# A change to a kernel

A Trainium2 kernel in raw Bass. Each change is traced through the code before it is run; then its result is given, and at the end why.

## The inputs

From the reference program:

~~~python
kernel_name = 'mk_xattn_ffn_d2_seqx_r4_0e161b'
~~~

The reference program's inputs, by name, type and shape:

~~~text
x: float32 [16, 128, 256]
ctx_1024: float32 [16, 128, 256]
mask_Bx1x1xS2_ik0: int32 [16, 1, 1, 128]
L0_xattn_Wq: float32 [256, 256]
L0_xattn_bq: float32 [256]
L0_xattn_Wk: float32 [256, 256]
L0_xattn_bk: float32 [256]
L0_xattn_Wv: float32 [256, 256]
L0_xattn_bv: float32 [256]
L0_xattn_gamma: float32 [256]
L0_xattn_beta: float32 [256]
L0_ffn_Wr: float32 [8, 256]
L0_ffn_br: float32 [8]
L0_ffn_Wl1: float32 [8, 256, 1024]
L0_ffn_bl1: float32 [8, 1024]
L0_ffn_Wl2: float32 [8, 512, 256]
L0_ffn_bl2: float32 [8, 256]
L0_ffn_biases_N: float32 [8]
L1_xattn_Wq: float32 [256, 1024]
L1_xattn_Wk: float32 [256, 1024]
L1_xattn_Wv: float32 [256, 1024]
L1_xattn_Wk_ip: float32 [256, 1024]
L1_xattn_Wv_ip: float32 [256, 1024]
L1_xattn_Wk_ap: float32 [256, 1024]
L1_xattn_Wv_ap: float32 [256, 1024]
L1_xattn_Wo: float32 [1024, 256]
L1_xattn_bo: float32 [256]
L1_xattn_rel_k: float32 [33, 64]
L1_xattn_rel_v: float32 [33, 64]
L1_xattn_alpha: float32 []
L1_xattn_beta: float32 []
L1_ffn_w1: float32 [1024, 256]
L1_ffn_conv_w: float32 [1024, 1, 3]
L1_ffn_conv_b: float32 [1024]
L1_ffn_w2: float32 [256, 1024]
~~~

## The kernel

This version passes the check below. Parts that the changes do not touch are left out, as marked.

~~~python
from contextlib import ExitStack
import numpy as np
import concourse.bass as bass
from concourse import mybir
F32 = mybir.dt.float32
BF16 = mybir.dt.bfloat16
I32 = mybir.dt.int32
U32 = mybir.dt.uint32
ALU = mybir.AluOpType
ACT = mybir.ActivationFunctionType
X = mybir.AxisListType.X
P = 128
NB = 16
D = 256
KD = D // P
NH = 16
DH0 = D // NH
STRIP = 32
HPT = P // STRIP
# ... lines 20 to 23 left out
EPS = 1e-5
TEXT, IMG = 77, 16
# ... lines 26 to 32 left out
N_TILES = (NB * P * TOPK + NE * (P - 1)) // P
class Link:
    def __init__(self, eng, sem, per):
        self.eng, self.sem, self.per, self.n, self.base = eng, sem, per, 0, 0
    def begin(self, b):
        self.base, self.n = b * self.per, 0
    def add(self, ins):
        ins.then_inc(self.sem, 1)
        self.n += 1
        assert self.n <= self.per, self.n
        return self.base + self.n
    def wait(self, count):
        apart(self.eng, self.sem, count)
    def __call__(self, ins):
        self.wait(self.add(ins))
    def end(self):
        assert self.n == self.per, (self.n, self.per)
def since(eng, sem, count):
    if isinstance(count, int) and count <= 0:
        return
    eng.wait_ge(sem, count)
def apart(eng, sem, count):
    if not isinstance(count, int):
        count = eng.to_reg(count)
        eng.wait_ge(sem, 1)
    since(eng, sem, count)
def constants():
    c = {}
# ... lines 61 to 66 stand in the diff
    e = np.arange(NE, dtype=np.float32)
    c["expert"] = np.tile(e, (P, 1))
    c["list"] = np.tile(e * ROWS_E, (P, 1))
    c["sizes"] = np.tile(np.arange(NB, dtype=np.float32) * P, (P, 1))
    c["upto"] = np.tile((e[None, :] <= e[:, None]).astype(np.float32).reshape(1, -1), (P, 1))
    c["tiles"] = np.tile(np.arange(N_TILES, dtype=np.float32), (P, 1))
    i, j = np.arange(P)[:, None], np.arange(TEXT)[None, :]
    c["behind_band"] = (j - i >= MAXREL).astype(np.float32)
# ... lines 75 to 82 left out
def layer0(nc, t, shared):
    with ExitStack() as ctx:
        early, used = shared["early"], [0]
        def sb(name, shape, dt=F32):
            n = int(np.prod(shape[1:]))
            if dt != F32 or used[0] + n > early.shape[1]:
                return ctx.enter_context(nc.sbuf_tensor(name, shape, dt))
            a = early[:, used[0]:used[0] + n]
            used[0] += n
            if len(shape) == 3:
                a = a.rearrange("p (a b) -> p a b", a=shape[1])
            if len(shape) == 4:
                a = a.rearrange("p (a b c) -> p a b c", a=shape[1], b=shape[2])
            return a
        def ps(name, shape, dt=F32):
            return ctx.enter_context(nc.psum_tensor(name, shape, dt))
        def sem(name):
            shared["semaphores"].append(nc.alloc_semaphore(name=name))
            return shared["semaphores"][-1]
        const = shared["const"]
        def cst(name):
            a, z = CONST_AT[name]
            return const[:, a:z]
        ident, before, ones = cst("ident"), cst("before"), cst("ones")
# ... lines 107 to 119 left out
        x_in = [sb(f"a_x{p}", [P, D]) for p in range(2)]
        cT = [sb(f"a_cT{p}", [P, KD, P]) for p in range(2)]
        mask_in = [sb(f"a_mask{p}", [P, P], I32) for p in range(2)]
        x_res = [sb(f"a_xr{p}", [P, D]) for p in range(2)]
        c_res = [sb(f"a_cr{p}", [P, D]) for p in range(2)]
        keep = [sb(f"a_keep{p}", [P, P]) for p in range(2)]
        stat = sb("a_stat", [P, 3, 6])
        agg = sb("a_agg", [P, 3, 2])
        rstd = sb("a_rstd", [P, 3, 2])
        xn = [sb(f"a_xn{p}", [P, D]) for p in range(2)]
# ... lines 130 to 134 left out
        top = sb("a_top", [P, HPT, MT0])
# ... lines 136 to 167 left out
        S = [ps(f"a_S{j}", [P, MT0, P]) for j in range(HPT)]
        M = [ps(f"a_M{j}", [P, 512]) for j in range(2)]
        T = [ps(f"a_T{j}", [P, 512]) for j in range(2)]
# ... lines 171 to 181 left out
        g = {n: sem("a_" + n) for n in names.split()}
        s_sc = [sem(f"a_scatter{p}") for p in range(2)]
        s_pad = [sem(f"a_pad{k}") for k in range(2)]
        s_count = sem("a_count")
        l_norm, l_max, l_out, l_choose, l_list, l_fin = (sem("al_" + n) for n in "norm max out choose list final".split())
        l_norm2 = sem("al_norm2")
        l_pool = [sem(f"al_pool{k}") for k in range(3)]
# ... lines 189 to 211 left out
        def there(b):
            return not isinstance(b, int) or 0 <= b < NB
# ... lines 214 to 216 left out
        def pad(eng, first):
            eng.wait_ge(s_count, 1)
            for e in range(first, NE, 2):
                n = eng.value_load(count_i[0:1, e:e + 1], min_val=0, max_val=NB * P)
                eng.dma_start(t["lists"][bass.ds(n + e * ROWS_E, P)], zeros[:, :]).then_inc(s_pad[first], 16)
            eng.wait_ge(s_pad[first], 16 * NE // 2)
        @block.sync
        def _(sp):
# ... lines 225 to 227 left out
            def load(b, p):
                since(sp, g["xn"], b - 1)
                since(sp, g["keep"], b - 1)
                sp.dma_start(x_in[p][:, :], rows_of(t["x"], b)).then_inc(s_in[p], 16)
                sp.dma_start(mask_in[p][:, :], t["mask"][bass.ds(b, 1)].rearrange("o s -> (o s)").partition_broadcast(P))\
                    .then_inc(s_in[p], 16)
# ... lines 234 to 236 left out
            def load_residual(b, p):
                since(sp, g["x1"], b - 1)
                sp.dma_start(x_res[p][:, :], rows_of(t["x"], b)).then_inc(s_res[p], 16)
# ... lines 240 to 265 left out
        def _(pool):
# ... lines 267 to 271 left out
            def inverse_std(link, eps, ready, done, b, k):
                apart(pool, ready, b + 1)
                link.begin(b)
                link(nc.gpsimd.tensor_scalar(rstd[:, k, 0:1], agg[:, k, 1:2], eps, None, ALU.add))
                nc.gpsimd.tensor_tensor(rstd[:, k, 1:2], rstd[:, k, 0:1], shared["mhalf"][:, :], ALU.pow).then_inc(done, 1)
            links = [Link(pool, l, 1) for l in l_pool]
            def std(n, b):
                eps, var, done = ((EPS, "var", "rstd"), (EPS0, "var1", "rstd1"), (EPS, "var2", "rstd2"))[n]
# ... lines 280 to 283 left out
                nc.gpsimd.tensor_tensor(x_res[p][:, :], x_res[p][:, :], beta[:, :], ALU.add).then_inc(g["res"], 1)
# ... lines 285 to 308 left out
        def _(act):
# ... lines 310 to 320 left out
            def queries(b, p):
                act.wait_ge(g["q_mm"], b + 1)
                since(act, g["s_mm"], b)
                for m in range(MT0):
                    ins = nc.scalar.activation(qT[:, m, :], M[0][:, m * P:(m + 1) * P], ACT.Identity,
                                               bias=bqs[:, m:m + 1], scale=SCALE0)
# ... lines 327 to 347 left out
            def exp_scores(b):
                act.wait_ge(g["score"], b + 1)
                nc.scalar.activation(escore[:, bass.ds(b, 1), :].rearrange("p o e -> p (o e)"), score[:, :], ACT.Exp,
                                     bias=negmax[:, 0:1]).then_inc(g["esc"], 1)
# ... lines 352 to 378 left out
        def _(pe):
            pe.wait_ge(s_const, 16)
            def transposes(b, p):
                pe.wait_ge(g["xn"], b + 1)
                since(pe, g["k_sb"], b)
                for c in range(KD):
                    ins = nc.tensor.transpose(M[1][:, c * P:(c + 1) * P], xn[p][:, c * P:(c + 1) * P], ident)
                ins.then_inc(g["t_mm"], 1)
# ... lines 387 to 491 left out
        def _(dve):
            dve.wait_ge(s_const, 16)
            norm, most, out, pick, place = (Link(dve, s, n) for s, n in
# ... lines 495 to 607 left out
            def list_counts(b):
                place.begin(b)
                dve.wait_ge(g["pos_mm"], b + 1)
                done = place.add(nc.vector.tensor_tensor(at_row[:, :], T[1][:, D + NE:D + 2 * NE], base[:, :], ALU.add))
# ... lines 612 to 635 left out
            def steps(b, i, p):
                front, ahead, behind, lists = there(b + 3), there(b + 1), there(b - 1), there(b - 2)
# ... lines 638 to 643 left out
                if front:
                    stats = norm_stats(b + 3, i + 1 + p, 1 - p)
# ... lines 646 to 701 left out
            fin(nc.vector.tensor_scalar(tt[:, :], cst("tiles"), last[:, 0:1], None, ALU.min))
# ... lines 703 to 713 left out
def experts(nc, t, shared):
    with ExitStack() as ctx:
        def sb(name, shape, dt=F32):
            return ctx.enter_context(nc.sbuf_tensor(name, shape, dt))
        def ps(name, shape, dt=F32):
            return ctx.enter_context(nc.psum_tensor(name, shape, dt))
        def sem(name):
            shared["semaphores"].append(nc.alloc_semaphore(name=name))
            return shared["semaphores"][-1]
        a, z = CONST_AT["ident"]
        ident = shared["const"][:, a:z]
        w1, w2, b1, b2 = (shared[n] for n in ("w1", "w2", "b1", "b2"))
# ... lines 726 to 741 left out
        Y = ps("b_Y", [P, D])
# ... lines 743 to 749 left out
        g = {n: sem("b_" + n) for n in names.split()}
# ... lines 751 to 760 left out
        def there(n):
            return not isinstance(n, int) or 0 <= n < N_TILES
        block = ctx.enter_context(nc.Block())
        @block.sync
        def _(sp):
            def load(n, p):
                at = tile_row[0:1, n:n + 1] if isinstance(n, int) else tile_row[0:1, bass.ds(n, 1)]
                row = sp.value_load(at, min_val=0, max_val=NE * ROWS_E - P)
                since(sp, g["rt_mm"], n - 1)
                sp.dma_start(rows[p][:, :], t["lists"][bass.ds(row, P)]).then_inc(s_in[p], 16)
# ... lines 771 to 783 left out
        def _(pool):
            nc.gpsimd.memset(zeros[:, :], 0.0).then_inc(s_zero, 1)
            def steps(n, i, p):
                pool.wait_ge(g["silu"], n + 1)
                pool.wait_ge(g["up"], n + 1)
                nc.gpsimd.tensor_tensor(up[p][:, :], up[p][:, :], gate[p][:, :], ALU.mult).then_inc(g["hid"], 1)
            by_tile(steps)(pool)
        @block.scalar
        def _(act):
            def rows_sb(n, i, p):
                act.wait_ge(g["rt_mm"], n + 1)
                since(act, g["u_mm"], n - 1)
                nc.scalar.activation(rowsT[p][:, :, :], RT[:, :, :], ACT.Copy).then_inc(g["rt_sb"], 1)
            def activate(n, p):
                act.wait_ge(g["gate"], n + 1)
                nc.scalar.activation(gate[p][:, :], gate[p][:, :], ACT.Silu).then_inc(g["silu"], 1)
# ... lines 800 to 803 left out
            def steps(n, i, p):
# ... lines 805 to 808 left out
                nc.scalar.activation(hidT[p][:, :, :], HT[:, :, :], ACT.Copy).then_inc(g["ht_sb"], 1)
# ... lines 810 to 813 left out
                if isinstance(n, int) and n == 3:
                    act.wait_ge(s_zero, 1)
                    for d in t["prob_rows"]:
                        act.dma_start(d, zeros[:, :].unsqueeze(1).to_broadcast([P, NH, BANDW])).then_inc(s_clear, 16)
# ... lines 818 to 823 left out
        def _(pe):
            pe.wait_ge(shared["s_experts"], shared["experts_ready"])
            def transposes(n, i, p):
                pe.wait_ge(s_in[p], 16 * (i + 1))
                since(pe, g["rt_sb"], n)
                for c in range(KD):
                    ins = nc.tensor.transpose(RT[:, c, :], rows[p][:, c * P:(c + 1) * P], ident)
                ins.then_inc(g["rt_mm"], 1)
# ... lines 832 to 847 left out
            def steps(n, i, p):
# ... lines 849 to 865 left out
                ins.then_inc(g["y_mm"], 1)
            by_tile(steps)(pe)
        @block.vector
        def _(dve):
            dve.wait_ge(shared["s_experts"], shared["experts_ready"])
            def combine():
                lk = Link(dve, l_combine, 8)
# ... lines 873 to 885 left out
                lk.end()
            def hidden(n, i, p):
                e = expert_of(dve, n)
                dve.wait_ge(g["g_mm"], n + 1)
                since(dve, g["hid"], n - 1)
                bias = b1[:, bass.ds(e, 1), :].rearrange("p o n -> p (o n)")
                nc.vector.tensor_tensor(gate[p][:, :], G[p][:, :], bias[:, 0:HE], ALU.add).then_inc(g["gate"], 1)
                dve.wait_ge(g["u_mm"], n + 1)
                since(dve, g["ht_mm"], n - 1)
                nc.vector.tensor_tensor(up[p][:, :], U[p][:, :], bias[:, HE:2 * HE], ALU.add).then_inc(g["up"], 1)
            hidden(0, 0, 0)
            combine()
            dve.wait_ge(s_b2, 16)
            def steps(n, i, p):
                if there(n + 1):
                    hidden(n + 1, i + p, 1 - p)
                e = expert_of(dve, n)
                dve.wait_ge(g["y_mm"], n + 1)
                since(dve, s_out[p], 16 * i)
                nc.vector.tensor_tensor(out[p][:, :], Y[:, :], b2[:, bass.ds(e, 1), :].rearrange("p o n -> p (o n)"), ALU.add)\
                    .then_inc(g["y_sb"], 1)
            by_tile(steps)(dve)
HID = 1024
# ... lines 909 to 914 stand in the diff
INNER = NH * DH1
MT1 = INNER // P
NREL = 2 * MAXREL + 1
NSTEP = NREL - 1
BH = P // NSTEP
BT = NH // BH
STREAMS = [(0, TEXT), (TEXT, TEXT + IMG), (TEXT + IMG, P)]
NS = len(STREAMS)
# ... lines 923 to 929 left out
SHORT = [(s, z - a) for s, (a, z) in enumerate(STREAMS) if s]
# ... lines 931 to 935 left out
TEXT_TILES = sum(s == 0 for s, _, _ in VALUE_TILES)
# ... lines 937 to 947 left out
class Turns:
    def __init__(self):
        self.n, self.bank = 0, 0
# ... lines 951 to 953 left out
    def begin(self, b, i, p):
        if not isinstance(b, int) or b == 2 * LOOP_END:
            self.n, self.bank = self.at(i, p), self.at(0, p) % 2
        else:
            assert b in (0, NB - 1) or (self.n == self.at(i, p) and self.bank == self.n % 2), (b, self.n)
    def next(self):
        n, k = self.n, self.bank
        self.n, self.bank = n + 1, 1 - k
        return n, k
def attention1(nc, t, shared):
    with ExitStack() as ctx:
        def sb(name, shape, dt=F32):
            return ctx.enter_context(nc.sbuf_tensor(name, shape, dt))
        def ps(name, shape, dt=F32):
            return ctx.enter_context(nc.psum_tensor(name, shape, dt))
        def sem(name):
            shared["semaphores"].append(nc.alloc_semaphore(name=name))
            return shared["semaphores"][-1]
        const = shared["const"]
        def cst(name):
            a, z = CONST_AT[name]
            return const[:, a:z]
        ident = cst("ident")
# ... lines 977 to 989 left out
        taps = sb("c_taps", [P, MH, 3])
# ... lines 991 to 994 left out
        two = range(2)
        wf, wunit = [weights[f"Wk{s}"].rearrange("p k n -> p (k n)") for s, _ in SHORT], shared["ffn_unit"]
        x_in = [sb(f"c_x{p}", [P, D]) for p in two]
# ... lines 998 to 1002 left out
        stat = [sb(f"c_stat{p}", [P, 6]) for p in two]
        agg = [sb(f"c_agg{p}", [P, 2]) for p in two]
        rstd = [sb(f"c_rstd{p}", [P, 2]) for p in two]
        xn = [sb(f"c_xn{p}", [P, D]) for p in two]
# ... lines 1007 to 1012 left out
        bias = [sb(f"c_bias{p}", [P, NH, TEXT]) for p in two]
# ... lines 1014 to 1023 left out
        top = sb("c_top", [P, NS, NH])
# ... lines 1025 to 1031 left out
        S = ps("c_S", [P, NH, P])
        T = [ps(f"c_T{k}", [P, 512]) for k in two]
# ... lines 1034 to 1065 left out
        g = {n: sem("c_" + n) for n in names.split()}
        l_front, l_sum, l_pool = (sem("cl_" + n) for n in "front sum pool".split())
# ... lines 1068 to 1072 left out
        def sheared(d, at, step, parts, width):
            part, head, _ = d.ap
# ... lines 1075 to 1085 left out
        def there(b):
            return not isinstance(b, int) or b < NB
# ... lines 1088 to 1091 left out
        def _(sp):
            def load(b, p):
                sp.dma_start(x_in[p][:, :], rows_of(t["x1"], b)).then_inc(s_in[p], 16)
# ... lines 1095 to 1101 left out
            def rel_in(b, i, p):
# ... lines 1103 to 1105 left out
                sp.dma_start(bias[p][:, :, :], sheared(rel_d[p], P - 1, -1, P, TEXT)).then_inc(s_relin[p], 16)
# ... lines 1107 to 1131 left out
            sp.dma_start(wf[0].rearrange("p (k n) -> p k n", k=KD), t["L1_w1T"].rearrange("(k p) n -> p k n", p=P)).then_inc(s_ffn, 16)
            sp.dma_start(wf[1].rearrange("p (k n) -> p k n", k=MH), t["L1_w2T"].rearrange("(k p) n -> p k n", p=P)).then_inc(s_ffn, 16)
# ... lines 1134 to 1172 left out
        def _(pool):
            lk = Link(pool, l_pool, 1)
# ... lines 1175 to 1180 left out
            def inverse_std(b, p):
                apart(pool, g["var"], b + 1)
                lk.begin(b)
                lk(nc.gpsimd.tensor_scalar(rstd[p][:, 0:1], agg[p][:, 1:2], EPS, None, ALU.add))
                nc.gpsimd.tensor_tensor(rstd[p][:, 1:2], rstd[p][:, 0:1], shared["mhalf"][:, :], ALU.pow).then_inc(g["rstd"], 1)
# ... lines 1186 to 1189 left out
            def normalise(b, p, h):
                hs = slice(h * HS, (h + 1) * HS)
                pool.wait_ge(g["share"], 2 * b + h + 1)
                for s, (a, z) in enumerate(STREAMS):
                    ins = nc.gpsimd.tensor_tensor(soft[p][:, hs, a:z], soft[p][:, hs, a:z],
                                                  share[:, s, hs].unsqueeze(2).to_broadcast([P, HS, z - a]), ALU.mult)
                ins.then_inc(g["soft"], 1)
            def tails(b, p):
                pool.wait_ge(g["soft"], 2 * b + 2)
                since(pool, g["bandv"], b)
                nc.gpsimd.tensor_tensor(far[:, :, :], soft[p][:, :, 0:TEXT],
                                        cst("behind_band").unsqueeze(1).to_broadcast([P, NH, TEXT]), ALU.mult).then_inc(g["tails"], 1)
            for p in two:
                gather(p, p)
            for h in two:
                nc.gpsimd.memset(relw[h][:, :, 0:REL_LO + 1], 0.0).then_inc(s_clear, 1)
            for n in "kv":
                nc.gpsimd.memset(steps_of[n][:, :], 0.0).then_inc(s_clear, 1)
            inverse_std(0, 0)
            gather(2, 0)
            inverse_std(1, 1)
# ... lines 1211 to 1217 stand in the diff
                if there(b + 2):
                    inverse_std(b + 2, p)
                if there(b + 3):
                    gather(b + 3, 1 - p)
                for h in range(2):
                    normalise(b, p, h)
                tails(b, p)
# ... lines 1225 to 1228 left out
        def _(act):
            turns = Turns()
            def empty(dst, view, **kw):
                n, k = turns.next()
                act.wait_ge(g["filled"], n + 1)
                nc.scalar.activation(dst, view(T[k]), ACT.Copy, **kw).then_inc(g["emptied"], 1)
            def parts(m):
                return lambda bank: bank[:, :].rearrange("p (m n) -> p m n", m=m)
            def projected(dst, tiles):
                for a, z in tiles:
# ... lines 1239 to 1244 left out
            def short_keys():
                def step(u, first):
# ... lines 1247 to 1290 left out
            def attended(b):
                since(act, g["y_mm"], b)
                for h in two:
                    act.wait_ge(g["pv_mm"], 4 * b + 2 * h + 2)
                    nc.scalar.activation(attT[:, h * MS:(h + 1) * MS, :], O[h][:, :, :], ACT.Copy).then_inc(g["o_sb"], 1)
# ... lines 1296 to 1338 left out
        def _(pe):
# ... lines 1340 to 1347 left out
            def transposes(parts):
                n, bank = turn()
                for j, part in enumerate(parts):
                    ins = nc.tensor.transpose(bank[0:part.shape[1], j * P:(j + 1) * P], part, ident)
                ins.then_inc(g["filled"], 1)
                return n
            def short_keys():
                for m in range(MT1):
                    for h in range(NGROUP):
                        _, bank = turn()
# ... lines 1358 to 1373 left out
            def rows(b, p):
                pe.wait_ge(g["xn"], b + 1)
# ... lines 1376 to 1431 left out
            def output(b, n_bands):
# ... lines 1433 to 1439 left out
                ins.then_inc(g["y_mm"], 1)
# ... lines 1441 to 1462 left out
            nc.tensor.matmul(O[0][:, 0, 0:2], cst("ones"), wsum[:, :], start=True, stop=True).then_inc(s_total, 1)
# ... lines 1464 to 1499 left out
        def _(dve):
            front = Link(dve, l_front, 2)
# ... lines 1502 to 1507 left out
            def rows(b, i, p):
# ... lines 1509 to 1519 left out
                nc.vector.bn_aggr(agg[p][:, :], stat[p][:, :]).then_inc(g["var"], 1)
            def rows_normal(b, p):
                dve.wait_ge(g["rstd"], b + 1)
                nc.vector.tensor_scalar(xn[p][:, :], x2[p][:, :], agg[p][:, 0:1], rstd[p][:, 1:2], ALU.subtract, ALU.mult)\
                    .then_inc(g["xn"], 1)
# ... lines 1525 to 1528 left out
            def less_max(b, i, p, h):
                lk = soft_l[h]
# ... lines 1531 to 1550 left out
            def shares(b, p, h):
# ... lines 1552 to 1559 left out
                nc.vector.tensor_tensor(share[:, :, hs], share[:, :, hs], coef[:, :, hs], ALU.mult).then_inc(g["share"], 1)
                sum_l.end()
            def ends(b, p):
                dve.wait_ge(g["tails"], b + 1)
                nc.vector.tensor_reduce(band[p][:, :, NSTEP - 1], far[:, :, :], X, ALU.add).then_inc(g["bandv"], 1)
            def output(b, i, p):
                dve.wait_ge(g["y_mm"], b + 1)
# ... lines 1567 to 1585 left out
            nc.vector.tensor_copy(first_v[:, :], relT["v"][:, 0:1].to_broadcast([P, P])).then_inc(s_steps, 1)
            dve.wait_ge(s_ffn, 32)
            for k in two:
                nc.vector.tensor_reduce(wsum[:, k:k + 1], wf[k], X, ALU.add, apply_absolute_value=True).then_inc(s_sums, 1)
            dve.wait_ge(s_setup, 1)
            nc.vector.memset(coef[:, 0, :], 1.0).then_inc(s_alpha, 1)
            for s in range(1, NS):
                nc.vector.tensor_scalar(coef[:, s, :], tanhs[:, s - 1:s].to_broadcast([P, NH]), 1.0, None, ALU.add).then_inc(s_alpha, 1)
# ... lines 1594 to 1625 left out
def feed_forward(nc, t, shared, out):
    with ExitStack() as ctx:
        def sb(name, shape, dt=F32):
            return ctx.enter_context(nc.sbuf_tensor(name, shape, dt))
        def ps(name, shape, dt=F32):
            return ctx.enter_context(nc.psum_tensor(name, shape, dt))
        def sem(name):
            shared["semaphores"].append(nc.alloc_semaphore(name=name))
            return shared["semaphores"][-1]
        const = shared["const"]
# ... lines 1636 to 1701 stand in the diff
                sp.dma_start(x_res[p][:, :], rows_of(t["x3"], b)).then_inc(s_res[p], 16)
            def store(b, p):
# ... lines 1704 to 1714 stand in the diff
                    store(b - 1, 1 - p)
            by_batch(steps)(sp)
            for p in two:
# ... lines 1718 to 1789 stand in the diff
                    for c in range(KD):
# ... lines 1791 to 1910 stand in the diff
    feed_forward(nc, t, shared, out)
def release_semaphores(nc, shared):
    nc.clear_and_free_semaphores(shared["semaphores"])
    nc.all_engine_barrier()
    shared["semaphores"] = []
def build(nc, t, out, phases="ABC"):
    with ExitStack() as ctx:
        def sb(name, shape, dt=F32):
            return ctx.enter_context(nc.sbuf_tensor(name, shape, dt))
        shared = {
            "const": sb("const", [P, CONST_W]),
            "mhalf": sb("mhalf", [P, 1]),
# ... lines 1923 to 1939 left out
        def load_layer1(eng, part):
            for name, dst in list(weights.items())[part]:
                eng.dma_start(dst, t["L1_" + name].rearrange("(k p) n -> p k n", p=P)).then_inc(shared["s_layer1"], 16)
        shared["load_layer1"] = load_layer1
        shared["b2"] = shared["early"][:, len(L1_EARLY) * size:].rearrange("p (e d) -> p e d", e=NE)
        t["lists"] = nc.dram_tensor("expert_lists", (NE * ROWS_E, D), F32, kind="Internal").ap()
# ... lines 1946 to 1949 left out
        with ExitStack() as moe:
            for name, shape in (("w1", [P, NE, KD, 2 * HE]), ("w2", [P, NE, KH, D]), ("b1", [P, NE, 2 * HE])):
                shared[name] = moe.enter_context(nc.sbuf_tensor("moe_" + name, shape, F32))
            def load_experts(eng, e, half):
# ... lines 1954 to 1956 left out
                rows = slice(half * P, (half + 1) * P)
                eng.dma_start(shared["w1"][:, bass.ds(e, 1), half, :], one(t["L0_Wl1"])[:, rows].rearrange("e p n -> p e n")).then_inc(s, 16)
                ks = slice(half * KH // 2, (half + 1) * KH // 2)
                eng.dma_start(shared["w2"][:, bass.ds(e, 1), ks, :].rearrange("p o k n -> p (o k) n"),
                              one(t["L0_Wl2"])[:, half * HE // 2:(half + 1) * HE // 2].rearrange("e (k p) n -> p (e k) n", p=P)).then_inc(s, 16)
                if half == 0:
                    eng.dma_start(shared["b1"][:, bass.ds(e, 1), :], one(t["L0_bl1"]).partition_broadcast(P)).then_inc(s, 16)
            shared["experts_ready"] = 16 * 5 * NE
            shared["load_experts"] = load_experts
            layer0(nc, t, shared)
# ... lines 1967 to 1973 stand in the diff
    a = np.zeros((w.shape[1], NH, STRIP), w.dtype)
    a[:, :, :DH0] = w.T.reshape(w.shape[1], NH, DH0)
    return a.reshape(w.shape[1], NH * STRIP)
def strip_bias(b, mask_row):
    a = np.zeros((NH, STRIP), b.dtype)
    a[:, :DH0] = b.reshape(NH, DH0)
    a[:, DH0] = mask_row
    return np.ascontiguousarray(a.reshape(MT0, P).T)
# ... lines 1982 to 1987 stand in the diff
    return {
        "L1_Wq": L1_xattn_Wq, "L1_Wk0": L1_xattn_Wk, "L1_Wk1": L1_xattn_Wk_ip, "L1_Wk2": L1_xattn_Wk_ap,
# ... lines 1990 to 1997 stand in the diff
           L0_ffn_biases_N, **layer1_inputs):
    c = np.ascontiguousarray
    arrays = {
        "x": x, "ctx": ctx_1024, "mask": mask_Bx1x1xS2_ik0.reshape(NB, P),
        "L0_wqT": strip_columns(L0_xattn_Wq), "L0_wkT": strip_columns(L0_xattn_Wk), "L0_wvT": c(L0_xattn_Wv.T),
        "L0_wrT": c(L0_ffn_Wr.T),
        "L0_bq": strip_bias(L0_xattn_bq, 1.0 / SCALE0), "L0_bk": strip_bias(L0_xattn_bk, MASKED), "L0_bv": L0_xattn_bv,
        "L0_gamma": L0_xattn_gamma, "L0_beta": L0_xattn_beta, "L0_br": L0_ffn_br, "L0_pick_bias": L0_ffn_biases_N,
        "L0_Wl1": L0_ffn_Wl1, "L0_bl1": L0_ffn_bl1, "L0_Wl2": L0_ffn_Wl2, "L0_bl2": L0_ffn_bl2,
        "ctxT": np.stack([transposed_context(a) for a in ctx_1024]),
        "text_ctxT": transposed_context(ctx_1024[:, :TEXT]),
        **{f"short_ctxT{s}": transposed_context(ctx_1024[:, a:z]) for s, (a, z) in enumerate(STREAMS) if s},
        "const": np.concatenate(list(CONST.values()), axis=1),
# ... lines 2011 to 2013 left out
def kernel(**inputs):
    import concourse.bacc as bacc
    from concourse.bass_utils import run_bass_kernel_spmd
    nc = bacc.Bacc("TRN2", target_bir_lowering=False, num_devices=1)
    arrays = layout(**{n: np.asarray(a) for n, a in inputs.items()})
    t = {n: nc.dram_tensor("in_" + n, a.shape, mybir.dt.from_np(a.dtype), kind="ExternalInput").ap() for n, a in arrays.items()}
# ... lines 2020 to 2023 left out
~~~

## The check

Each version is built for the chip and then run in the instruction-level simulator with its race detector on. The run must end, and the outputs must be finite and agree with the reference within bounds. A version can fail by a data race, a semaphore race, a deadlock, NaN or inf, wrong values, a read of memory that it has not written, or a refusal by the build. The simulator fills memory that was never written with NaN and refuses most reads of bytes that still belong to an earlier tile.

## Change 1, to the kernel above

~~~diff
--- before.py
+++ after.py
@@ -61,6 +61,7 @@
     c["ident"] = np.eye(P, dtype=np.float32)
     c["before"] = np.triu(np.ones((P, P), np.float32), 1)
     c["ones"] = np.ones((P, P), np.float32)
+    c["halves"] = np.concatenate([np.eye(P // 2, dtype=np.float32)] * 2)
     aug = np.zeros((P, 1), np.float32)
     aug[DH0::STRIP] = 1.0
     c["aug"] = aug
@@ -909,6 +910,7 @@
 MH = HID // P
 W_N = D * HID
 LEVELS = 127.0
+HALF = P // 2
 FLOOR = 1e-5
 ROUND = 1.5 * 2.0 ** 23
 DH1 = 64
@@ -1211,7 +1213,7 @@
             pool.wait_ge(s_w, W_READY)
             for m in range(MH):
                 for k in range(3):
-                    nc.gpsimd.tensor_scalar(shared["tap"][:, m, k, :], ident, taps[:, m, k:k + 1], None, ALU.mult)
+                    nc.gpsimd.tensor_scalar(shared["tap"][:, m, k, :], cst("halves"), taps[:, m, k:k + 1], None, ALU.mult)
             pool.wait_ge(s_folded, 3)
             residual(0, 0)
             def steps(b, i, p, first, last):
@@ -1636,66 +1638,69 @@
         def cst(name):
             a, z = CONST_AT[name]
             return const[:, a:z]
-        ident, ones = cst("ident"), cst("ones")
+        ident = cst("ident")
         two = range(2)
         wunit, tap = shared["ffn_unit"], shared["tap"]
         w1, w2 = (w.rearrange("p (k n) -> p k n", k=k) for w, k in zip(shared["ffn"], (KD, MH)))
         ident_b = sb("d_ident", [P, P], BF16)
         cbias = sb("d_cbias", [P, MH])
+        round_up = sb("d_round", [P, 1])
         x_in = [sb(f"d_x{p}", [P, D]) for p in two]
         x_res = [sb(f"d_xr{p}", [P, D]) for p in two]
         stat = sb("d_stat", [P, 6])
         agg = sb("d_agg", [P, 2])
-        rstd = sb("d_rstd", [P, 2])
+        rstd = sb("d_rstd", [P, 3])
         xn = sb("d_xn", [P, D])
-        peak = sb("d_peak", [P, 4])
-        unit = sb("d_unit", [P, 2])
+        peak1, inv1 = sb("d_peak1", [P, 1]), sb("d_inv1", [P, 1])
+        unit1 = [sb(f"d_unit1{p}", [P, 1]) for p in two]
         rnd = sb("d_rnd", [P, D])
         xi = [sb(f"d_xi{p}", [P, D], BF16) for p in two]
-        diag1 = [sb(f"d_diag1{p}", [P, P]) for p in two]
-        diag2 = sb("d_diag2", [P, P])
         xiT = sb("d_xiT", [P, KD, P], BF16)
         row1 = sb("d_row1", [P, P])
         row2 = sb("d_row2", [P, P])
         hp = [sb(f"d_hp{p}", [P, MH, P + 2]) for p in two]
         act_h = [sb(f"d_act{p}", [P, MH, P]) for p in two]
+        top = sb("d_top", [P, P])
+        peak2, unit2, inv2 = sb("d_peak2", [P, 1]), sb("d_unit2", [P, 1]), sb("d_inv2", [P, 1])
         gi = sb("d_gi", [P, MH, P], BF16)
         step = [sb(f"d_step{p}", [P, 1]) for p in two]
         res = [sb(f"d_res{p}", [P, D]) for p in two]
-        XT = ps("d_XT", [P, 8 * P], BF16)
         H = ps("d_H", [P, MH, P])
-        CV = ps("d_CV", [P, MH, P])
-        GT = ps("d_GT", [P, HID])
-        YR = ps("d_YR", [P, 512])
-        Y, R2, R1 = YR[:, 0:D], YR[:, D:D + P], YR[:, D + P:D + 2 * P]
+        CV = [ps(f"d_CV{k}", [P, 512]) for k in range(4)]
+        Y = ps("d_Y", [P, 512])
+        R = ps("d_R", [P, 4, P])
+        XT, (R1, R2, TT) = R[:, 0, :].bitcast(BF16), (R[:, k, :] for k in range(1, 4))
         s_w = sem("d_weights")
         s_pad = sem("d_pad")
         s_id = sem("d_id")
-        l_front, l_q, l_pool = (sem("dl_" + n) for n in "front quant pool".split())
+        l_norm, l_in, l_out, l_pool = (sem("dl_" + n) for n in "norm in out pool".split())
         s_in = [sem(f"d_in{p}") for p in two]
         s_res = [sem(f"d_res{p}") for p in two]
         s_out = [sem(f"d_out{p}") for p in two]
-        names = ("var rstd xi xt_mm xt_sb row1_mm row1_sb h_mm h cv_mm silu gt_mm peak2 diag2 row2_mm row2_sb scaled gi y_mm y")
+        names = ("var rstd xn inv1 rnd xi xt_mm xt_sb row1_mm row1_sb h_mm h cv_mm silu top tt_mm inv2 row2_mm row2_sb scaled rounded "
+                 "gi step y_mm y")
         g = {n: sem("d_" + n) for n in names.split()}
         def by_batch(steps):
             def run(eng):
-                for b in range(-2, 4):
+                for b in range(-5, 4):
                     steps(b, b // 2, b % 2)
-                with eng.Fori(2, NB // 2 - 2) as i:
+                with eng.Fori(2, NB // 2 - 3) as i:
                     for p in range(2):
                         steps(i * 2 + p, i, p)
-                for b in range(NB - 4, NB + 1):
+                for b in range(NB - 6, NB + 1):
                     steps(b, b // 2, b % 2)
             return run
         def there(b):
             return not isinstance(b, int) or 0 <= b < NB
         def rows_of(d, b):
             return d[bass.ds(b, 1)].rearrange("o p d -> (o p) d")
+        def tiles_of(half):
+            return [(half * 2 + u + cross * MH // 2, cross, CV[half * 2 + cross][:, u * P:(u + 1) * P]) for u in two for cross in two]
         block = ctx.enter_context(nc.Block())
         @block.sync
         def _(sp):
             def load(b, p):
-                since(sp, g["xi"], b - 1)
+                since(sp, g["xn"], b - 1)
                 sp.dma_start(x_in[p][:, :], rows_of(t["x3"], b)).then_inc(s_in[p], 16)
             def load_residual(b, p):
                 since(sp, g["y"], b - 1)
@@ -1704,11 +1709,10 @@
                 sp.wait_ge(g["y"], b + 1)
                 sp.dma_start(rows_of(out, b), res[p][:, :]).then_inc(s_out[p], 16)
             load(0, 0)
-            load(1, 1)
             sp.dma_start(cbias[:, :], t["L1_conv_b"]).then_inc(s_w, 16)
             def steps(b, i, p):
-                if there(b + 4):
-                    load(b + 4, p)
+                if there(b + 6):
+                    load(b + 6, p)
                 if there(b):
                     load_residual(b, p)
                 if there(b - 1):
@@ -1718,72 +1722,84 @@
                 sp.wait_ge(s_out[p], 16 * (NB // 2))
         @block.gpsimd
         def _(pool):
-            lk = Link(pool, l_pool, 1)
+            lk = Link(pool, l_pool, 2)
             def inverse_std(b):
+                since(pool, g["xn"], b)
                 apart(pool, g["var"], b + 1)
                 lk.begin(b)
                 lk(nc.gpsimd.tensor_scalar(rstd[:, 0:1], agg[:, 1:2], EPS, None, ALU.add))
-                nc.gpsimd.tensor_tensor(rstd[:, 1:2], rstd[:, 0:1], shared["mhalf"][:, :], ALU.pow).then_inc(g["rstd"], 1)
-            def scale(b, p):
-                pool.wait_ge(g["row2_sb"], b + 1)
-                nc.gpsimd.tensor_tensor(act_h[p][:, :, :], act_h[p][:, :, :], row2[:, :].unsqueeze(1).to_broadcast([P, MH, P]), ALU.mult)\
-                    .then_inc(g["scaled"], 1)
+                lk(nc.gpsimd.tensor_tensor(rstd[:, 1:2], rstd[:, 0:1], shared["mhalf"][:, :], ALU.pow))
+                nc.gpsimd.tensor_scalar(rstd[:, 2:3], agg[:, 0:1], rstd[:, 1:2], -1.0, ALU.mult, ALU.mult).then_inc(g["rstd"], 1)
             nc.gpsimd.tensor_copy(ident_b[:, :], ident).then_inc(s_id, 1)
-            inverse_std(0)
+            nc.gpsimd.memset(round_up[:, :], ROUND).then_inc(s_pad, 1)
             for p in two:
                 nc.gpsimd.memset(hp[p][:, :, 0:1], 0.0).then_inc(s_pad, 1)
                 nc.gpsimd.memset(hp[p][:, :, P + 1:P + 2], 0.0).then_inc(s_pad, 1)
             def steps(b, i, p):
-                if there(b + 3):
-                    inverse_std(b + 3)
-                if there(b):
-                    scale(b, p)
+                if there(b + 5):
+                    inverse_std(b + 5)
             by_batch(steps)(pool)
         @block.scalar
         def _(act):
             act.wait_ge(s_w, 16)
+            act.wait_ge(s_pad, 5)
+            def normal(b, p):
+                act.wait_ge(g["rstd"], b + 1)
+                since(act, g["rnd"], b)
+                nc.scalar.activation(xn[:, :], x_in[p][:, :], ACT.Identity, bias=rstd[:, 2:3], scale=rstd[:, 1:2]).then_inc(g["xn"], 1)
+            def whole_rows(b):
+                act.wait_ge(g["inv1"], b + 1)
+                since(act, g["xi"], b)
+                nc.scalar.activation(rnd[:, :], xn[:, :], ACT.Identity, bias=round_up[:, 0:1], scale=inv1[:, 0:1]).then_inc(g["rnd"], 1)
             def rows_sb(b):
                 act.wait_ge(g["xt_mm"], b + 1)
                 since(act, g["h_mm"], b)
-                nc.scalar.activation(xiT[:, :, :], XT[:, 0:D].rearrange("p (k n) -> p k n", k=KD), ACT.Copy).then_inc(g["xt_sb"], 1)
+                nc.scalar.activation(xiT[:, :, :], XT.rearrange("p (k n) -> p k n", k=KD), ACT.Copy).then_inc(g["xt_sb"], 1)
             def steps_sb(b):
                 act.wait_ge(g["row1_mm"], b + 1)
                 since(act, g["h"], b)
-                nc.scalar.activation(row1[:, :], R1, ACT.Copy).then_inc(g["row1_sb"], 1)
+                nc.scalar.activation(row1[:, :], R1, ACT.Copy, scale=wunit[:, 0:1]).then_inc(g["row1_sb"], 1)
             def activate(b, p, half):
                 act.wait_ge(g["cv_mm"], 2 * b + half + 1)
                 since(act, g["gi"], b - 1)
-                for m in range(half * MH // 2, (half + 1) * MH // 2):
-                    ins = nc.scalar.activation(act_h[p][:, m, :], CV[:, m, :], ACT.Silu, bias=cbias[:, m:m + 1])
+                for m, _, region in tiles_of(half):
+                    ins = nc.scalar.activation(act_h[p][:, m, :], region, ACT.Silu, bias=cbias[:, m:m + 1])
                 ins.then_inc(g["silu"], 1)
             def scales_sb(b):
                 act.wait_ge(g["row2_mm"], b + 1)
                 since(act, g["scaled"], b)
                 nc.scalar.activation(row2[:, :], R2, ACT.Copy).then_inc(g["row2_sb"], 1)
+            def whole_columns(b, p):
+                act.wait_ge(g["scaled"], b + 1)
+                nc.scalar.activation(act_h[p][:, :, :], act_h[p][:, :, :], ACT.Identity, bias=round_up[:, 0:1]).then_inc(g["rounded"], 1)
             def steps(b, i, p):
+                if there(b):
+                    activate(b, p, 1)
+                if there(b - 1):
+                    whole_columns(b - 1, 1 - p)
                 if there(b + 2):
                     rows_sb(b + 2)
+                    steps_sb(b + 2)
+                if there(b + 3):
+                    whole_rows(b + 3)
+                if there(b + 1):
+                    activate(b + 1, 1 - p, 0)
                 if there(b):
                     scales_sb(b)
-                if there(b + 1):
-                    for half in two:
-                        activate(b + 1, 1 - p, half)
-                if there(b + 2):
-                    steps_sb(b + 2)
+                if there(b + 4):
+                    normal(b + 4, p)
             by_batch(steps)(act)
         @block.tensor
         def _(pe):
             pe.wait_ge(s_id, 1)
             def transposes(b, p):
                 pe.wait_ge(g["xi"], b + 1)
-                since(pe, g["xt_sb"], b)
+                since(pe, g["row2_sb"], b - 2)
                 for c in range(KD):
                     ins = nc.tensor.transpose(XT[:, c * P:(c + 1) * P], xi[p][:, c * P:(c + 1) * P], ident_b[:, :])
                 ins.then_inc(g["xt_mm"], 1)
-            def hidden(b, p):
-                since(pe, g["y"], b - 2)
-                since(pe, g["row2_sb"], b - 1)
-                nc.tensor.matmul(R1, ones, diag1[p][:, :], start=True, stop=True).then_inc(g["row1_mm"], 1)
+                nc.tensor.matmul(R1, unit1[p][:, 0:1].to_broadcast([P, P]), ident, start=True, stop=True).then_inc(g["row1_mm"], 1)
+            def hidden(b):
                 pe.wait_ge(g["xt_sb"], b + 1)
                 since(pe, g["h"], b)
                 for m in range(MH):
@@ -1791,120 +1807,127 @@
                         ins = nc.tensor.matmul(H[:, m, :], w1[:, c, m * P:(m + 1) * P], xiT[:, c, :], start=(c == 0), stop=(c == KD - 1))
                 ins.then_inc(g["h_mm"], 1)
             def convolve(b, p, half):
-                pe.wait_ge(g["h"], b + 1)
-                since(pe, g["silu"], 2 * (b - 1) + half + 1)
-                for m in range(half * MH // 2, (half + 1) * MH // 2):
-                    for k in range(3):
-                        ins = nc.tensor.matmul(CV[:, m, :], tap[:, m, k, :], hp[p][:, m, k:k + P], start=(k == 0), stop=(k == 2))
+                if half == 0:
+                    pe.wait_ge(g["h"], b + 1)
+                apart(pe, g["silu"], 2 * (b - 1) + half + 1)
+                for k in range(3):
+                    for m, cross, region in tiles_of(half):
+                        for a in two:
+                            r, c = a * HALF, (a ^ cross) * HALF
+                            ins = nc.tensor.matmul(region[c:c + HALF, :], tap[r:r + HALF, m, k, :], hp[p][r:r + HALF, m, k:k + P],
+                                                   start=(k == 0), stop=(k == 2), tile_position=(r, c))
                 ins.then_inc(g["cv_mm"], 1)
-            def activated(b, p):
-                pe.wait_ge(g["silu"], 2 * b + 2)
-                since(pe, g["peak2"], b)
-                for m in range(MH):
-                    ins = nc.tensor.transpose(GT[:, m * P:(m + 1) * P], act_h[p][:, m, :], ident)
-                ins.then_inc(g["gt_mm"], 1)
+            def highest(b):
+                pe.wait_ge(g["top"], b + 1)
+                if there(b + 2):
+                    pe.wait_ge(g["row1_sb"], b + 3)
+                nc.tensor.transpose(TT, top[:, :], ident).then_inc(g["tt_mm"], 1)
             def scales(b):
-                pe.wait_ge(g["diag2"], b + 1)
-                since(pe, g["y"], b)
-                if there(b + 1):
-                    pe.wait_ge(g["row1_sb"], b + 2)
-                nc.tensor.matmul(R2, ones, diag2[:, :], start=True, stop=True).then_inc(g["row2_mm"], 1)
+                pe.wait_ge(g["inv2"], b + 1)
+                nc.tensor.matmul(R2, inv2[:, 0:1].to_broadcast([P, P]), ident, start=True, stop=True).then_inc(g["row2_mm"], 1)
             def output(b):
                 pe.wait_ge(g["gi"], b + 1)
                 since(pe, g["y"], b)
-                if there(b + 2):
-                    pe.wait_ge(g["row1_sb"], b + 3)
                 for m in range(MH):
-                    ins = nc.tensor.matmul(Y, gi[:, m, :], w2[:, m, :], start=(m == 0), stop=(m == MH - 1))
+                    ins = nc.tensor.matmul(Y[:, 0:D], gi[:, m, :], w2[:, m, :], start=(m == 0), stop=(m == MH - 1))
                 ins.then_inc(g["y_mm"], 1)
             def steps(b, i, p):
+                if there(b + 1):
+                    convolve(b + 1, 1 - p, 0)
                 if there(b):
-                    activated(b, p)
+                    highest(b)
+                if there(b + 2):
+                    hidden(b + 2)
                 if there(b - 1):
                     output(b - 1)
-                if there(b + 1):
-                    convolve(b + 1, 1 - p, 0)
-                if there(b + 2):
-                    transposes(b + 2, p)
                 if there(b):
                     scales(b)
                 if there(b + 1):
                     convolve(b + 1, 1 - p, 1)
-                if there(b + 2):
-                    hidden(b + 2, p)
+                if there(b + 3):
+                    transposes(b + 3, 1 - p)
             by_batch(steps)(pe)
         @block.vector
         def _(dve):
-            front_l, quant_l = Link(dve, l_front, 7), Link(dve, l_q, 4)
+            norm_l, in_l, out_l = Link(dve, l_norm, 1), Link(dve, l_in, 2), Link(dve, l_out, 2)
             def stats(b, i, p):
-                front_l.begin(b)
+                norm_l.begin(b)
+                since(dve, g["var"], b)
                 dve.wait_ge(s_in[p], 16 * (i + 1))
-                return front_l.add(nc.vector.bn_stats(stat[:, :], x_in[p][:, :]))
-            def variance(done):
-                front_l.wait(done)
+                return norm_l.add(nc.vector.bn_stats(stat[:, :], x_in[p][:, :]))
+            def variance(b, done):
+                since(dve, g["rstd"], b)
+                norm_l.wait(done)
                 nc.vector.bn_aggr(agg[:, :], stat[:, :]).then_inc(g["var"], 1)
+            def units(b, p):
+                in_l.begin(b)
+                dve.wait_ge(g["xn"], b + 1)
+                in_l(nc.vector.tensor_reduce(peak1[:, :], xn[:, :], X, ALU.max, apply_absolute_value=True))
+                since(dve, g["row1_mm"], b - 1)
+                in_l(nc.vector.tensor_scalar(unit1[p][:, :], peak1[:, :], FLOOR, 1.0 / LEVELS, ALU.max, ALU.mult))
+                since(dve, g["rnd"], b)
+                nc.vector.reciprocal(inv1[:, :], unit1[p][:, :]).then_inc(g["inv1"], 1)
             def whole_rows(b, p):
-                dve.wait_ge(g["rstd"], b + 1)
-                front_l(nc.vector.tensor_scalar(xn[:, :], x_in[p][:, :], agg[:, 0:1], rstd[:, 1:2], ALU.subtract, ALU.mult))
-                front_l(nc.vector.tensor_reduce(peak[:, 0:1], xn[:, :], X, ALU.max, apply_absolute_value=True))
-                front_l(nc.vector.tensor_scalar(unit[:, 0:1], peak[:, 0:1], FLOOR, 1.0 / LEVELS, ALU.max, ALU.mult))
-                front_l(nc.vector.reciprocal(peak[:, 1:2], unit[:, 0:1]))
-                front_l(nc.vector.tensor_scalar(rnd[:, :], xn[:, :], peak[:, 1:2], LEVELS, ALU.mult, ALU.min))
-                front_l(nc.vector.tensor_scalar(rnd[:, :], rnd[:, :], -LEVELS - 1.0, ROUND, ALU.max, ALU.add))
-                front_l.end()
+                dve.wait_ge(g["rnd"], b + 1)
                 since(dve, g["xt_mm"], b - 1)
-                nc.vector.tensor_scalar(xi[p][:, :], rnd[:, :], -ROUND, None, ALU.add)
-                since(dve, g["row1_mm"], b - 1)
-                nc.vector.tensor_scalar(diag1[p][:, :], ident, unit[:, 0:1], wunit[:, 0:1], ALU.mult, ALU.mult).then_inc(g["xi"], 1)
+                nc.vector.tensor_scalar(xi[p][:, :], rnd[:, :], -ROUND, LEVELS, ALU.add, ALU.min).then_inc(g["xi"], 1)
             def hidden(b, p):
                 dve.wait_ge(g["h_mm"], b + 1)
                 dve.wait_ge(g["row1_sb"], b + 1)
                 since(dve, g["cv_mm"], 2 * (b - 1))
                 nc.vector.tensor_tensor(hp[p][:, :, 1:P + 1], H[:, :, :], row1[:, :].unsqueeze(1).to_broadcast([P, MH, P]), ALU.mult)\
                     .then_inc(g["h"], 1)
-            def peaks(b):
-                dve.wait_ge(g["gt_mm"], b + 1)
-                nc.vector.tensor_reduce(peak[:, 2:3], GT[:, :], X, ALU.max, apply_absolute_value=True).then_inc(g["peak2"], 1)
+            def highest(b, p):
+                dve.wait_ge(g["silu"], 2 * b + 2)
+                since(dve, g["tt_mm"], b)
+                nc.vector.tensor_reduce(top[:, :], act_h[p][:, :, :].rearrange("p m n -> p n m"), X, ALU.max, apply_absolute_value=True)\
+                    .then_inc(g["top"], 1)
             def scales(b, p):
-                quant_l.begin(b)
-                dve.wait_ge(g["peak2"], b + 1)
-                quant_l(nc.vector.tensor_scalar(unit[:, 1:2], peak[:, 2:3], FLOOR, 1.0 / LEVELS, ALU.max, ALU.mult))
-                quant_l(nc.vector.reciprocal(peak[:, 3:4], unit[:, 1:2]))
+                out_l.begin(b)
+                dve.wait_ge(g["tt_mm"], b + 1)
+                out_l(nc.vector.tensor_reduce(peak2[:, :], TT, X, ALU.max))
+                since(dve, g["step"], b)
+                out_l(nc.vector.tensor_scalar(unit2[:, :], peak2[:, :], FLOOR, 1.0 / LEVELS, ALU.max, ALU.mult))
                 since(dve, g["row2_mm"], b)
-                nc.vector.tensor_scalar(diag2[:, :], ident, peak[:, 3:4], None, ALU.mult).then_inc(g["diag2"], 1)
-                quant_l.add(nc.vector.tensor_scalar(step[p][:, :], unit[:, 1:2], wunit[:, 1:2], None, ALU.mult))
+                nc.vector.reciprocal(inv2[:, :], unit2[:, :]).then_inc(g["inv2"], 1)
+                nc.vector.tensor_scalar(step[p][:, :], unit2[:, :], wunit[:, 1:2], None, ALU.mult).then_inc(g["step"], 1)
+            def scaled(b, p):
+                dve.wait_ge(g["row2_sb"], b + 1)
+                nc.vector.tensor_tensor(act_h[p][:, :, :], act_h[p][:, :, :], row2[:, :].unsqueeze(1).to_broadcast([P, MH, P]), ALU.mult)\
+                    .then_inc(g["scaled"], 1)
             def whole_columns(b, p):
-                dve.wait_ge(g["scaled"], b + 1)
-                quant_l(nc.vector.tensor_scalar(act_h[p][:, :, :], act_h[p][:, :, :], LEVELS, -LEVELS - 1.0, ALU.min, ALU.max))
-                quant_l.end()
+                dve.wait_ge(g["rounded"], b + 1)
                 since(dve, g["y_mm"], b)
-                nc.vector.tensor_scalar(gi[:, :, :], act_h[p][:, :, :], ROUND, -ROUND, ALU.add, ALU.add).then_inc(g["gi"], 1)
+                nc.vector.tensor_scalar(gi[:, :, :], act_h[p][:, :, :], -ROUND, LEVELS, ALU.add, ALU.min).then_inc(g["gi"], 1)
             def output(b, i, p):
                 dve.wait_ge(g["y_mm"], b + 1)
+                dve.wait_ge(g["step"], b + 1)
                 dve.wait_ge(s_res[p], 16 * (i + 1))
                 since(dve, s_out[p], 16 * i)
-                nc.vector.scalar_tensor_tensor(res[p][:, :], Y, step[p][:, 0:1], x_res[p][:, :], ALU.mult, ALU.add)\
+                nc.vector.scalar_tensor_tensor(res[p][:, :], Y[:, 0:D], step[p][:, 0:1], x_res[p][:, :], ALU.mult, ALU.add)\
                     .then_inc(g["y"], 1)
-            variance(stats(0, 0, 0))
-            whole_rows(0, 0)
-            dve.wait_ge(s_pad, 4)
+            dve.wait_ge(s_pad, 5)
             def steps(b, i, p):
-                if there(b + 3):
-                    done = stats(b + 3, i + 1 + p, 1 - p)
                 if there(b):
-                    peaks(b)
-                if there(b + 3):
-                    variance(done)
+                    highest(b, p)
+                if there(b - 1):
+                    whole_columns(b - 1, 1 - p)
                 if there(b):
                     scales(b, p)
+                if there(b + 2):
+                    hidden(b + 2, p)
+                if there(b + 5):
+                    done = stats(b + 5, i + 2 + p, 1 - p)
+                if there(b):
+                    scaled(b, p)
+                if there(b + 3):
+                    whole_rows(b + 3, 1 - p)
                 if there(b - 1):
                     output(b - 1, i - 1 + p, 1 - p)
-                if there(b + 3):
-                    whole_rows(b + 3, 1 - p)
-                if there(b):
-                    whole_columns(b, p)
-                if there(b + 2):
-                    hidden(b + 2, p)
+                if there(b + 5):
+                    variance(b + 5, done)
+                if there(b + 4):
+                    units(b + 4, p)
             by_batch(steps)(dve)
 def layer1(nc, t, shared, out):
     attention1(nc, t, shared)
@@ -1967,7 +1990,7 @@
             release_semaphores(nc, shared)
             experts(nc, t, shared)
         shared["ffn"] = [sb(f"ffn_w{k}", [P, W_N // P], BF16)[:, :] for k in range(2)]
-        shared["tap"] = sb("ffn_tap", [P, MH, 3, P])
+        shared["tap"] = sb("ffn_tap", [P, MH, 3, HALF])
         shared["ffn_unit"] = sb("ffn_unit", [P, 2])
         layer1(nc, t, shared, out)
 def strip_columns(w):
@@ -1982,6 +2005,9 @@
 def transposed_context(a):
     a = a.reshape(-1, KD, P).transpose(2, 1, 0)
     return a.reshape(P, -1)
+def crossed_halves(a):
+    a = a.reshape(2, MH // 2, 2, HALF, -1)
+    return np.stack([a[0], a[1][:, ::-1]]).reshape(HID, -1)
 def layout1(L1_xattn_Wq, L1_xattn_Wk, L1_xattn_Wv, L1_xattn_Wk_ip, L1_xattn_Wv_ip, L1_xattn_Wk_ap, L1_xattn_Wv_ap, L1_xattn_Wo,
             L1_xattn_bo, L1_xattn_rel_k, L1_xattn_rel_v, L1_xattn_alpha, L1_xattn_beta, L1_ffn_w1, L1_ffn_conv_w, L1_ffn_conv_b,
             L1_ffn_w2):
@@ -1990,8 +2016,8 @@
         "L1_Wv0": L1_xattn_Wv, "L1_Wv1": L1_xattn_Wv_ip, "L1_Wv2": L1_xattn_Wv_ap, "L1_Wo": L1_xattn_Wo, "L1_bo": L1_xattn_bo,
         "L1_relk": np.concatenate([L1_xattn_rel_k.T] * 2), "L1_relv": np.concatenate([L1_xattn_rel_v.T] * 2),
         "L1_alphas": np.stack([L1_xattn_alpha, L1_xattn_beta]),
-        "L1_w1T": L1_ffn_w1.T, "L1_w2T": L1_ffn_w2.T, "L1_conv_w": L1_ffn_conv_w.reshape(HID, 3),
-        "L1_conv_b": L1_ffn_conv_b.reshape(MH, P).T,
+        "L1_w1T": L1_ffn_w1.T, "L1_w2T": crossed_halves(L1_ffn_w2.T), "L1_conv_w": L1_ffn_conv_w.reshape(HID, 3),
+        "L1_conv_b": crossed_halves(L1_ffn_conv_b).reshape(MH, P).T,
     }
 def layout(x, ctx_1024, mask_Bx1x1xS2_ik0, L0_xattn_Wq, L0_xattn_bq, L0_xattn_Wk, L0_xattn_bk, L0_xattn_Wv, L0_xattn_bv,
            L0_xattn_gamma, L0_xattn_beta, L0_ffn_Wr, L0_ffn_br, L0_ffn_Wl1, L0_ffn_bl1, L0_ffn_Wl2, L0_ffn_bl2,
~~~

### Trace

**Step 1, inventory.**
- `constants`: adds `c["halves"]`, two stacked 64x64 identities, 64 columns. `HALF = 64`.
- attention1, Pool: `shared["tap"][:, m, k, :]` is built from `halves`; the tap tile shrinks to `[P, MH, 3, 64]`.
- feed_forward buffers: `diag1`, `diag2`, `peak` and `unit` go; `round_up`, `peak1`, `inv1`, `unit1`, `top`, `peak2`, `unit2`, `inv2` come; `rstd` gets 3 columns.
- PSUM: H, four CV banks, Y, and R holding XT, R1, R2, TT.
- Semaphores: `xn inv1 rnd top tt_mm inv2 rounded step` are new; the links are renamed.
- `by_batch`: prologue -5..3, loop i=2..4, tail 10..16.
- SP: loads six ahead, guarded by `xn`. Pool: two-link std. ACT: `normal`, `whole_rows`, `whole_columns`.
- PE: tiled `convolve`, `highest`, broadcast stationary operands. DVE: reordered chain.
- Layout: `crossed_halves` on `w2T` and `conv_b`.

**Step 2, PSUM space.** H is 8*128*4 = 4096 bytes, two banks. CV takes four banks, Y `[P, 512]` one, R 4*128*4 = 2048 bytes one. That is 8 of 8, so it fits exactly.

**Step 3, taps and layout.** Is the diagonal right when a half is crossed? `tap[r:r+64]` holds a diagonal of `taps` over 64 rows, and its output goes to partitions c..c+63 with `c = (a ^ cross) * HALF`. For m=0..3 nothing moves; for m=4..7 the halves of the 128 channels swap. `np.stack([a[0], a[1][:, ::-1]])` swaps the same halves for `w2T` and the bias. This is consistent; `tile_position=(r, c)` agrees with the start partitions.

**Step 4, loop ranges.** The prologue's last b is 3; i=2 gives 4 and 5; i=4 gives 8 and 9; the tail starts at 10. In the loop the farthest index is 9+6 = 15, inside NB. Loads: `load(0, 0)`, then steps(-5) loads 1, and so on to 15 at b=9. There is no hole.

**Step 5, the shared R bank.** Can PE write R while ACT or DVE reads it? `transposes(b)` runs at the end of steps(b-3) and waits `xi >= b+1`. On DVE, `whole_rows(b)` follows `hidden(b-1)`, which has waited `row1_sb >= b`; ACT copies XT before R1, so both old reads are over. It also waits `row2_sb >= b-2`, covering R2 of batch b-3; TT was reduced before `inv2`, which PE waited on in `scales(b-3)`. For b=1, where the `row2_sb` wait is void, `xi >= 2` still follows `hidden(0)`. `highest(b)` has `pe.wait_ge(g["row1_sb"], b + 3)`, after the copies of b+2; in the tail, `top` follows `scaled(b-1)`, which waited `row2_sb`. Every pairing of writes with reads has an edge.

**Step 6, deadlock.** Batch 4: PE `convolve(5, 0)` needs `h >= 6`, from DVE steps(3). `highest(4)` needs `top`, which needs `silu >= 10`, from ACT's first action in steps(4), whose `cv_mm >= 10` came in PE steps(3). `row1_sb >= 7` comes from ACT `steps_sb(6)`, after `whole_columns(3)` whose `scaled` is in DVE steps(3). `hidden(6)` then feeds DVE; `output(3)` needs `gi >= 4`, which DVE gives early after ACT's `rounded`. `inv2`, `row2_mm`, `row2_sb` and `scaled(4)` follow. DVE `units(8)` waits `xn >= 9`, last in ACT steps(4), whose `rstd >= 9` came in steps(3). No cycle shows.

**Step 7, DVE and ACT data.** `unit1` reads `peak1` after `in_l`; `reciprocal` reads `unit1` after `in_l`; `inv2` and `step` read `unit2` after `out_l`. `output` waits `g["step"]`. `xn` is overwritten only after `rnd >= b`, and that ACT read follows the DVE peak through `inv1`. `act_h[p]` is refilled after `gi >= b-1`, that is, batch b-2 consumed. `rstd` waits `xn`; `agg` waits `rstd`. `round_up` is written by Pool with `s_pad`, and five increments match the waits of 5. All closed.

**Step 8, the convolution's banks.** For half 0, `tiles_of` gives (m=0, CV[0] columns 0..127), (m=4, CV[1] columns 0..127), (m=1, CV[0] columns 128..255), (m=5, CV[1] columns 128..255). Row tiles: CV[0] partitions 0..63 always come from r=0 and 64..127 from r=64; in CV[1] they are crossed, but still one row tile per quadrant. So two row tiles never share a bank and quadrant. That collision question closes on `(a ^ cross) * HALF`.

**Step 9, accumulation across k.** `for k in range(3)` is now the outer loop, with `start=(k == 0)`. Are two groups open in one bank and quadrant? Trip k=0, a=0: the matmul for m=0 starts in CV[0], partitions 0..63, columns 0..127, setting the written bits there. Two tiles later m=1 starts in CV[0], partitions 0..63, columns 128..255. The Trainium skill's PSUM page states that such a first matmul clears the bits over the whole 2 KiB bank in the quadrants it writes, whichever columns it covers. The bits of m=0 are then clear, its data staying.

Trip k=1: m=0 arrives without start, finds clear bits, and overwrites: tap 0 is lost. It sets the bits again. m=1 finds its bits set and adds. Trip k=2: both add. So m=0 ends as tap1 + tap2 only, and m=1 is complete.

**Step 10, extent.** The same happens in CV[1] to m=4, and in half 1 to m=2 (CV[2]) and m=6 (CV[3]); a=1 repeats it in the other quadrants of each bank. Four of eight channel tiles lose their first tap in every batch. The removed loop had m outside and k inside, closing each group before the next start. No operand here restricts the clear to columns, and R, H and Y do not share this: H completes c=0,1 per m.

**Step 11, other operands.** `unit1[p][:, 0:1].to_broadcast([P, P])` as stationary gives R1[i, n] = unit1[n], the row wanted. XT is 256 bf16 in 512 bytes; each transpose has an even run on a 4-byte start. Dropping the lower clamp is harmless, since the unit comes from the absolute peak. ACT `Copy` with a pointer scale is something on which the Trainium skill does not say whether this builder takes it; that leaves a small risk of refusal.

**Step 12, weighing.** By the PSUM page, the overwrite in step 9 is, on a chip, certain on every schedule, finite, and silent; dropping a convolution tap on half the channels changes SiLU inputs and so the output at full scale. No race, hang or unwritten read was found before it. Wrong values are the forecast.

Verdict before the run: it gives wrong values (chance of passing: 8 in 100).

### Result

The version failed with a data race.

~~~text
PsumBankConflict: PSUM bank conflict (core 0): Activation READ(d_R) and the earlier PE WRITE(d_R) both use PSUM bank 7, partitions 0-31, and nothing orders them: the earlier instruction is PE instruction #3514 and engine Activation is only synchronized with PE instructions through #3513.
Prior Instruction I-8799 :  PE Matmult out=[dt.float32@d_R_set+128:[[512, 128], [1, 128]]] in=[dt.float32@const_set:[[661, 128], [1, 128]], dt.float32@d_unit10_set:[[1, 128], [0, 128]]] start_tensor_calc=True stop_tensor_calc=True tile_size=(128, 128) tile_position=(0, 0)  update:S[d_row1_mm]++1
Current Instruction I-8425 : ACT Activation wait:S[d_xt_mm]>=1 out=[dt.bfloat16@d_xiT_set:[[256, 128], [1, 256]]] in=[dt.bfloat16@d_R_set:[[1024, 128], [1, 256]], 0, 1, 0] func=ActivationFunctionType.Copy  update:S[d_xt_sb]++1
~~~

## Trying a fix

The message sets the Activation copy of XT into `d_xiT`, released by `d_xt_mm>=1`, beside PE instruction #3514, which writes `d_R_set+128`, that is R1. Activation is synchronized only through #3513, the transpose that increments `xt_mm`. `transposes` issues R1 directly afterwards, in the same bank 7, so both can run at once. The change moved that matmul there and put XT and R1 into one tile `R`; for `transposes`, step 5 checked only reads of older batches. ACT must wait until R1 is written: `row1_mm` comes later in PE order and covers the transposes. No wait stands between them, so this costs no new dependency. The other R readers are already ordered. Separately, steps 9 and 10 hold: interleaved starts in one CV bank lose a tap, so `convolve` must finish one pair before the next starts.

~~~diff
--- before.py
+++ after.py
@@ -1753,5 +1753,5 @@
                 nc.scalar.activation(rnd[:, :], xn[:, :], ACT.Identity, bias=round_up[:, 0:1], scale=inv1[:, 0:1]).then_inc(g["rnd"], 1)
             def rows_sb(b):
-                act.wait_ge(g["xt_mm"], b + 1)
+                act.wait_ge(g["row1_mm"], b + 1)
                 since(act, g["h_mm"], b)
                 nc.scalar.activation(xiT[:, :, :], XT.rearrange("p (k n) -> p k n", k=KD), ACT.Copy).then_inc(g["xt_sb"], 1)
@@ -1811,10 +1811,12 @@
                     pe.wait_ge(g["h"], b + 1)
                 apart(pe, g["silu"], 2 * (b - 1) + half + 1)
-                for k in range(3):
-                    for m, cross, region in tiles_of(half):
-                        for a in two:
-                            r, c = a * HALF, (a ^ cross) * HALF
-                            ins = nc.tensor.matmul(region[c:c + HALF, :], tap[r:r + HALF, m, k, :], hp[p][r:r + HALF, m, k:k + P],
-                                                   start=(k == 0), stop=(k == 2), tile_position=(r, c))
+                tiles = tiles_of(half)
+                for pair in (tiles[:2], tiles[2:]):
+                    for k in range(3):
+                        for m, cross, region in pair:
+                            for a in two:
+                                r, c = a * HALF, (a ^ cross) * HALF
+                                ins = nc.tensor.matmul(region[c:c + HALF, :], tap[r:r + HALF, m, k, :], hp[p][r:r + HALF, m, k:k + P],
+                                                       start=(k == 0), stop=(k == 2), tile_position=(r, c))
                 ins.then_inc(g["cv_mm"], 1)
             def highest(b):
~~~

The XT copy now follows both PE writes of its batch, and `transposes` of the next batch still follows the copy of R1. No cycle arises, because R1 needs nothing from that copy. Each CV pair holds one tile per bank, so its three taps add up before another start clears the written bits. Increment counts and space stay the same. What remains is a fault in ordering or values that the early stop hid. Chance of passing: 82 in 100.

The patched version passed the check.

The pass confirms the new wait: the XT copy now starts after the R1 write, and the race is gone. This cures the fault and gives up only the overlap of that copy with R1. No run tested the `convolve` hunk alone, so it is not proven; it interleaves fewer channel tiles. The patched version was not run on a chip.

## Why change 1 failed

The rule comes from the message and from the Trainium skill's PSUM page: two engines may not touch one bank and quadrant at once, even at different columns.

Before the change XT filled a bank of its own, and R1 was a slice of `YR` in another, so an ACT read of XT could run beside the R1 matmul.

A chip could meet the fault as well: the PSUM page measures `PSUM_COLLISION`, status 1004 and wrong data for the reader when such accesses overlap. Whether these two overlap on a given execute is timing, not run.

The trace in hindsight. Step 5 is false. It asked "Can PE write R while ACT or DVE reads it?" and compared `transposes(b)` only with readers of earlier batches, concluding "Every pairing of writes with reads has an edge." It left out the same batch, although step 2 had placed R in one bank.

Steps 9 and 10 found a second fault by the PSUM page's rule, and the patched version removes it too. The first run stopped at the race and the second held both hunks, so the wrong values themselves never showed in a run. Step 12's "No race" rested on step 5, and so did its forecast of wrong values as the first failure.

To carry over. When a change packs several PSUM views into one bank and the same quadrants, check each reader's wait against every PE write there issued after the increment it waits on, in the same batch too. An increment placed before a later write does not cover that write: the reader must wait for the write, or the write must wait for the reader.
